# A change to a kernel

A Trainium2 kernel in raw Bass. Each change is traced through the code before it is run; then its result is given, and at the end why.

## The inputs

From the reference program:

~~~python
kernel_name = 'mk_xattn_ffn_d2_seqx_r4_a445f1'
~~~

The reference program's inputs, by name, type and shape:

~~~text
x: float32 [16, 128, 256]
ctx_1024: float32 [16, 128, 256]
mask_BxS2_if1: int32 [16, 128]
L0_xattn_igate_w: float32 [8, 768]
L0_xattn_igate_b: float32 [8]
L0_xattn_fgate_w: float32 [8, 768]
L0_xattn_fgate_b: float32 [8]
L0_xattn_ln_scale: float32 [256]
L0_ffn_w_gate: int32 [768, 256]
L0_ffn_w_up: int32 [768, 256]
L0_ffn_w_down: int32 [256, 768]
L1_xattn_W: float32 [256, 256]
L1_xattn_diagonal: float32 [256]
L1_ffn_w1_w: float32 [1024, 256]
L1_ffn_w1_s: float32 [1024]
L1_ffn_w2_w: float32 [1024, 256]
L1_ffn_w2_s: float32 [1024]
L1_ffn_h1_w: float32 [1024, 1024]
L1_ffn_h1_s: float32 [1024]
L1_ffn_h2_w: float32 [1024, 1024]
L1_ffn_h2_s: float32 [1024]
L1_ffn_w3_w: float32 [256, 1024]
L1_ffn_w3_s: float32 [256]
~~~

## The kernel

This version passes the check below. Parts that the changes do not touch are left out, as marked.

~~~python
from contextlib import ExitStack
import concourse.bass as bass
from concourse import mybir
from concourse.alu_op_type import AluOpType as ALU
ACT = mybir.ActivationFunctionType
F32 = mybir.dt.float32
F32R = mybir.dt.float32r
BF16 = mybir.dt.bfloat16
I32 = mybir.dt.int32
U16 = mybir.dt.uint16
AX = mybir.AxisListType
P = 128
NB, S, D = 16, 128, 256
NH, DH = 8, 32
KD = D // P
Q = 4
G = NB // Q
GT = Q * S
HB = 768
MB = HB // P
HD = 1024
MD = HD // P
VW = DH + 1
PVW = P
UN = 2 * Q
RA = 3 + 3 * Q
MOVES = 16 * 6
MASKED = 1e30
BIG = 3e38
SCALE_B = 1.0 / 127.0
RS_DH = float(DH) ** -0.5
NEG = -10000.0
EXP_ONLY, EXP_AND_LN, SILU = 0, 6, 18
EPS = 1e-6
CONSTS = 16 * 10
W_ALL = 2 * KD * HD + MD * D + 2 * MD * HD
SEC_W1, SEC_W2 = 0, KD * HD
SEC_W3 = 2 * KD * HD
SEC_H1 = SEC_W3 + MD * D
SEC_H2 = SEC_H1 + MD * HD
FLAG_BUFS = 4
FLAG_ITEMS = G * FLAG_BUFS
FLAG_W = W_ALL // FLAG_ITEMS
RING = 2
ITEMS_G = 3 * MD + 2
ROW = 4 * P
class Chain:
    def __init__(self, eng, sem, per, index):
        self.eng, self.sem, self.per, self.base, self.n = eng, sem, per, index * per, 0
    def step(self, ins):
        ins.then_inc(self.sem, 1)
        self.n += 1
    def settle(self):
        self.eng.wait_ge(self.sem, self.base + self.n)
    def settle_apart(self):
        self.settle()
        self.eng.sem_inc(self.sem, 1)
        self.n += 1
    def start_apart(self):
        self.eng.sem_inc(self.sem, 1)
        self.n += 1
    def end(self):
        assert self.n == self.per, (self.n, self.per)
def two_layers(nc, x_in, ctx_in, ctxT_in, mask_in, gw_in, gb_in, lns_in, l0gu_in, l0d_in, xaw_in, diag_in,
# ... lines 65 to 67 left out
    sizes = {F32: 4, F32R: 4, I32: 4, BF16: 2, U16: 2}
    def place(at, name, shape, dt):
        n = sizes[dt]
        for d in shape[1:]:
            n *= d
        t = nc.alloc_sbuf_tensor_at(name, shape, dt, offset=at[0])
        at[0] += (n + 31) // 32 * 32
        return t
    def sem(name):
        return es.enter_context(nc.semaphore(name))
    with es:
# ... lines 79 to 118 left out
        onec = place(base, "onec", [P, 1], F32)
# ... lines 120 to 144 left out
        V = V_row.rearrange("p u q (h w) -> p u q h w", w=VW)
# ... lines 146 to 153 left out
        d1 = [work]
        hA = place(d1, "hA", [P, 2, MD, GT], F32R)
        hBt = place(d1, "hBt", [P, 2, MD, GT], F32R)
        r2 = [max(r1[0], d1[0])]
        r2b = [r2[0] + MD * HD * 4]
        h1 = place([r2[0]], "h1", [P, MD, HD], F32R)
        h2 = place([r2b[0]], "h2", [P, MD, HD], F32R)
        a2 = [r2[0]]
        Qb = place(a2, "Qb", [P, 2, 2, KD, Q, S], F32R)
        kstA = place(a2, "kstA", [P, KD, GT], F32)
        Dt = place(a2, "Dt", [P, 2, Q, S], F32)
        Ct = place(a2, "Ct", [P, 2, Q, S], F32)
        gw = place(a2, "gw", [P, 2, 2 * KD, P], F32R)
        assert a2[0] <= r2b[0]
        a3 = [r2b[0]]
        Rr = place(a3, "Rr", [RA, 2, Q, 2, Q, S], BF16)
        Lr = place(a3, "Lr", [RA, 2, 2, Q, S], BF16)
        gsb = place(a3, "gsb", [2 * NH, GT], F32)
        NR = NH * Q
        gi = place(a3, "gi", [NR, S], F32)
        gf = place(a3, "gf", [NR, S], F32)
        gb = place(a3, "gb", [NR, 2], F32)
        fab = place(a3, "fab", [NR, S], F32)
        fmn = place(a3, "fmn", [NR, S], F32)
        fl = place(a3, "fl", [NR, S], F32)
        one_r = place(a3, "one_r", [NR, S], F32)
        cs = place(a3, "cs", [NR, S], F32)
        Z = place(a3, "Z", [NR, 2, S], F32)
        zr = place(a3, "zr", [NR, 2, S], F32)
        zp = place(a3, "zp", [NR, 3, 2, S], BF16)
        Er = place(a3, "Er", [NR, S], F32)
        b3 = [r2b[0]]
        hB = place(b3, "hB", [P, 2, MB, GT], F32R)
        silB = place(b3, "silB", [P, 2, GT], F32)
        hfB = place(b3, "hfB", [P, 2, GT], F32)
        assert a3[0] <= b3[0]
        ET = place(b3, "ET", [P, 2, NR], F32)
        assert b3[0] <= nc.sbuf_usable_end, b3[0]
        ps = es.enter_context(nc.psum_tensor("ps", [P, 8, GT], F32))
        TR, EX, QK, PV = 0, 2, 4, 6
        GB, UB, OB = 2, 4, 6
        PJ, SCB, ATB = 2, 4, 5
        names = """x_first x_second x_rest ident_ld gw_ld consts mask_ld mask_free hi_ld
            raw_here raw_seen hnm_ready hve_ready lns_ready gw_lo gw_cast const_set mv_ready rstd_ready xn_ready tr_done xhi_done xlo_done x_free
            khi_done klo_done gate_done gate_copied gate_moved ab_ready ln_ready ncs_ready er_ready z_ready
            z_moved er_turned et_ready expo_done d_ready qk_done c_ready pv_done pv_used hstat_ready hrs_ready
            flag_used flag_sums flag_tot flag_ready l0_lo gu_done silu_ready hf_ready hhi_ready hlo_ready
            down_done xA_done xB_done kr_done qr_done krc_done qrc_done sc_done sm_ready al_ready at_done at_ready
            av_done xC_done d_pre d_sil d_h32 d_hi d_lo d_act d_out xD_done
            qb0_set ndiag rrs_ready idb_ready dh_own ot_ready dve_prep dve_a2 dve_unit dve_b centred dve_d pool_own act_own out_done pe_own w_ld h1_ld h2_ld""".split()
        s = {n: sem(n) for n in names}
        qb_ld = [sem(f"qb_ld{i}") for i in range(2)]
        flag_ld = [sem(f"flag_ld{i}") for i in range(FLAG_BUFS)]
        ring_ld = [sem(f"ring_ld{i}") for i in range(RING)]
        ctxT_ld = [sem(f"ctxT_ld{i}") for i in range(2)]
        v_ld = [sem(f"v_ld{i}") for i in range(2)]
        Cts = (Ct, CtB)
        def out_slot(q):
            return ps[:, (OB, OB + 1, UB, UB + 1)[q], 0:D]
        def tr_bank(c):
            return ps[:, TR + c, :]
        def part_made(eng, part):
            if part < 2:
                eng.wait_ge(s["dve_a2"], (6, 8)[part])
            else:
                eng.wait_ge(s["z_ready"], 1)
        def move_rows(sp, u):
            for part in range(3):
                sp.dma_start(Rr[part:part + 1, u, :, :, :, :], zp[:, part, 0, :]).then_inc(s["z_moved"], 16)
                sp.dma_start(Lr[3 + part * Q:3 + part * Q + Q, u, :, :, :], zp[:, part, 1, :])\
                    .then_inc(s["z_moved"], 16)
        block = es.enter_context(nc.Block())
        @block.sync
        def _(sp):
            sp.dma_start(x[:, 0:Q, :], x_in[0:Q].rearrange("b s d -> s b d")).then_inc(s["x_first"], 16)
            sp.dma_start(graw[:, :, :], gw_in).then_inc(s["gw_ld"], 16)
            sp.dma_start(kstA[:, :, :], ctxT_in[:, :, 0:GT]).then_inc(ctxT_ld[0], 16)
            sp.dma_start(idf[:, :], ident_in).then_inc(s["ident_ld"], 16)
            sp.dma_start(gb[:, :], gb_in).then_inc(s["consts"], 16)
            for u in range(2):
                sp.dma_start(Rr[3:RA, u, :, :, :, :], ones_rows_in[3:RA]).then_inc(s["consts"], 16)
                sp.dma_start(Lr[0:3, u, :, :, :], ones_rows_in[0:3, 0]).then_inc(s["consts"], 16)
            sp.dma_start(tri[:, :, :], tri_in).then_inc(s["consts"], 16)
            sp.dma_start(x[:, Q:2 * Q, :], x_in[Q:2 * Q].rearrange("b s d -> s b d")).then_inc(s["x_second"], 16)
            sp.dma_start(lns[:, :], lns_in.partition_broadcast(P)).then_inc(s["consts"], 16)
            sp.dma_start(s3[:, :], s3_in.partition_broadcast(P)).then_inc(s["consts"], 16)
            sp.dma_start(scol[:, :, :], s_cols_in).then_inc(s["consts"], 16)
            sp.dma_start(diag[:, :], diag_in).then_inc(s["consts"], 16)
            sp.wait_ge(s["klo_done"], 1)
            sp.dma_start(kstA[:, :, :], ctxT_in[:, :, GT:2 * GT]).then_inc(ctxT_ld[1], 16)
            def values(g, u):
                for q in range(Q):
                    sp.dma_start(V[:, u, q, 0:NH, 0:DH],
                                 ctx_in[Q * g + q].rearrange("t (h d) -> t h d", d=DH)).then_inc(v_ld[u], 16)
            def queries_in(g, u, q):
                if q == 0:
                    sp.wait_ge(s["xlo_done"], KD * (g + 1))
                    sp.wait_ge(s["xhi_done"], KD * (g + 1))
                sp.wait_ge(s["qk_done"], UN * g + 2 * q + 2)
                for j in range(Q):
                    sp.dma_start(Qb[DH * j:DH * j + DH, q % 2, :, :, j, :].bitcast(F32),
                                 xT[DH * j:DH * j + DH, u, :, :, q * S:(q + 1) * S].bitcast(F32))\
                        .then_inc(qb_ld[q % 2], 16)
            def gates_in(g):
                sp.wait_ge(s["gate_copied"], g + 1)
                sp.dma_start(gi[:, :], gsb[0:NH, :].rearrange("h (q t) -> h q t", q=Q)).then_inc(s["gate_moved"], 16)
                sp.dma_start(gf[:, :], gsb[NH:2 * NH, :].rearrange("h (q t) -> h q t", q=Q))\
                    .then_inc(s["gate_moved"], 16)
            def lead_in(g, u):
                sp.wait_ge(s["z_ready"], g + 1)
                move_rows(sp, u)
                queries_in(g, u, 0)
                queries_in(g, u, 1)
            sp.wait_ge(s["const_set"], 2)
            sp.wait_ge(s["qb0_set"], 1)
            values(0, 0)
            sp.wait_ge(s["gate_copied"], 1)
            sp.dma_start(gi[:, :], gsb[0:NH, :].rearrange("h (q t) -> h q t", q=Q)).then_inc(s["gate_moved"], 16)
            queries_in(0, 0, 0)
            for g in range(2, G):
                sp.dma_start(x[:, Q * g:Q * g + Q, :], x_in[Q * g:Q * g + Q].rearrange("b s d -> s b d"))\
                    .then_inc(s["x_rest"], 16)
            for part in range(3):
                part_made(sp, part)
                sp.dma_start(Rr[part:part + 1, 0, :, :, :, :], zp[:, part, 0, :]).then_inc(s["z_moved"], 16)
            queries_in(0, 0, 1)
            with sp.Fori(0, 2) as i:
                for u in range(2):
                    g = 2 * i + u
                    gn = g + 1 if u == 0 else G // 2
                    with sp.If(i < 1):
                        sp.wait_ge(s["klo_done"], 2 + u)
                        sp.dma_start(kstA[:, :, :], ctxT_in[:, :, (2 + u) * GT:(3 + u) * GT])\
                            .then_inc(ctxT_ld[u], 16)
                    queries_in(g, u, 2)
                    def early():
                        gates_in(gn)
                        sp.wait_ge(s["pv_done"], Q * g + 2)
                        values(gn, 1 - u)
                    if u == 0:
                        early()
                    else:
# ... lines 296 to 331 left out
            def stores(g):
                for q in range(Q):
                    sp.wait_ge(s["xD_done"], Q + Q * g + q + 1)
                    sp.dma_start(out[Q * g + q], x[:, Q * g + q, :]).then_inc(s["out_done"], 16)
            with sp.If(fl_reg > 0):
                sp.wait_ge(s["w_ld"], 48)
                with sp.Fori(0, G) as g:
                    n = 0
                    def block_in(dst, src):
                        nonlocal n
                        if n < RING:
                            sp.wait_ge(s["d_out"], Q * g + 1)
                        else:
                            sp.wait_ge(s["d_pre"], 3 * MD * g + n - RING + 1)
                        sp.dma_start(dst, src).then_inc(ring_ld[n % RING], 16)
                        n += 1
# ... lines 348 to 358 left out
            with sp.Else():
                for g in range(G):
                    stores(g)
            sp.wait_ge(s["out_done"], 16 * NB)
        @block.gpsimd
        def _(pool):
            own = [0]
            def step(ins):
                ins.then_inc(s["pool_own"], 1)
                own[0] += 1
            def settle():
                pool.wait_ge(s["pool_own"], own[0])
            step(nc.gpsimd.memset(mhalf[:, :], -0.5))
            step(nc.gpsimd.memset(gw[:, :, :, :].bitcast(F32), 0.0))
            nc.gpsimd.memset(Qb[:, 0, :, :, :, :].bitcast(F32), 0.0).then_inc(s["qb0_set"], 1)
            nc.gpsimd.memset(V[:, :, :, :, :], 1.0).then_inc(s["const_set"], 1)
            def inv_root(n):
                pool.wait_ge(s["mv_ready"], n + 1)
                nc.gpsimd.tensor_tensor(rstd[:, :], ve[:, :], mhalf[:, :], ALU.pow).then_inc(s["rstd_ready"], 1)
            step(nc.gpsimd.memset(epsD[:, :], 1e-5 * D))
            settle()
            inv_root(0)
            pool.wait_ge(s["gw_ld"], 16)
            step(nc.gpsimd.tensor_tensor(gsum[:, :, :], graw[:, KD:2 * KD, :], graw[:, 2 * KD:3 * KD, :], ALU.add))
            settle()
            W = 2 * NH
            step(nc.gpsimd.tensor_copy(gw[:, 0, 0:KD, 0:W], graw[:, 0:KD, :]))
            step(nc.gpsimd.tensor_copy(gw[:, 0, KD:2 * KD, 0:W], gsum[:, :, :]))
            settle()
            nc.gpsimd.tensor_tensor(gw[:, 1, 0:KD, 0:W], graw[:, 0:KD, :], gw[:, 0, 0:KD, 0:W], ALU.subtract)\
                .then_inc(s["gw_lo"], 1)
            nc.gpsimd.tensor_tensor(gw[:, 1, KD:2 * KD, 0:W], gsum[:, :, :], gw[:, 0, KD:2 * KD, 0:W], ALU.subtract)\
                .then_inc(s["gw_lo"], 1)
            def k_lo(n, kst, u):
                pool.wait_ge(s["khi_done"], n + 1)
                nc.gpsimd.tensor_tensor(kT[:, u, 1, :, :], kst, kT[:, u, 0, :, :], ALU.subtract)\
                    .then_inc(s["klo_done"], 1)
            inv_root(1)
            pool.wait_ge(s["z_moved"], MOVES)
            def pieces(i, u):
                gu = (slice(None), bass.ds(i, 1), u)
                pool.dma_start(l0[:, bass.ds(i, 1), u, :], l0gu_in[gu]).then_inc(s["hi_ld"], 16)
                pool.dma_start(rawgu[:, bass.ds(i, 1), u, :], l0gu_in[gu]).then_inc(s["hi_ld"], 16)
                if u == 0:
                    pool.dma_start(xaw[:, 0, bass.ds(i, 1), :], xaw_in[:, bass.ds(i, 1), :]).then_inc(s["hi_ld"], 16)
                    pool.dma_start(rawx[:, bass.ds(i, 1), :], xaw_in[:, bass.ds(i, 1), :]).then_inc(s["hi_ld"], 16)
                else:
                    m = bass.ds(i * (MB // 2), MB // 2)
                    pool.dma_start(l0d[:, m, :], l0d_in[:, m, :]).then_inc(s["hi_ld"], 16)
                    pool.dma_start(rawd[:, bass.ds(i, 1), :, :].rearrange("p a m w -> p (a m) w"), l0d_in[:, m, :])\
                        .then_inc(s["hi_ld"], 16)
            pieces(0, 0)
            def lows(i):
                nc.gpsimd.tensor_tensor(xaw[:, 1, bass.ds(i, 1), :], rawx[:, bass.ds(i, 1), :],
                                        xaw[:, 0, bass.ds(i, 1), :], ALU.subtract).then_inc(s["l0_lo"], 1)
            def h_root(b, par):
                pool.wait_ge(s["hstat_ready"], b + 1)
                nc.gpsimd.tensor_tensor(hve[:, par:par + 1], hss[:, par:par + 1], epsD[:, 0:1], ALU.add)\
                    .then_inc(s["hve_ready"], 1)
                pool.wait_ge(s["hve_ready"], b + 1)
                nc.gpsimd.tensor_tensor(hrs[:, par:par + 1], hve[:, par:par + 1], mhalf[:, 0:1], ALU.pow)\
                    .then_inc(s["hrs_ready"], 1)
# ... lines 421 to 448 left out
            for k in range(MD):
                pool.dma_start(h1[:, k, :], w_all_in[:, SEC_H1 + k * HD:SEC_H1 + (k + 1) * HD])\
                    .then_inc(s["h1_ld"], 16)
            for g in range(G):
                if 1 <= g < 3:
# ... lines 454 to 459 left out
            pool.dma_start(w1[:, :, :], w_all_in[:, SEC_W1:SEC_W2].rearrange("p (k f) -> p k f", k=KD))\
                .then_inc(s["w_ld"], 16)
            pool.dma_start(w2[:, :, :], w_all_in[:, SEC_W2:SEC_W3].rearrange("p (k f) -> p k f", k=KD))\
                .then_inc(s["w_ld"], 16)
            pool.dma_start(w3[:, :, :], w_all_in[:, SEC_W3:SEC_H1].rearrange("p (k f) -> p k f", k=MD))\
                .then_inc(s["w_ld"], 16)
            with pool.Fori(0, 2) as i:
                for u in range(2):
# ... lines 468 to 470 left out
                    for c in range(MD // G):
                        k = g * (MD // G) + c
                        pool.dma_start(h2[:, bass.ds(k, 1), :], w_all_in[:, bass.ds(k * HD + SEC_H2, HD)])\
                            .then_inc(s["h2_ld"], 16)
                    if u == 0:
                        inv_root(2 * G + g + 2)
# ... lines 477 to 489 left out
        def _(pe):
# ... lines 491 to 495 left out
            def turn_x(n, first=False):
                pe.wait_ge(s["xn_ready"], n + 1)
                if not first:
                    pe.wait_ge(s["xlo_done"], KD * n)
                for c in range(KD):
                    for q in range(Q):
                        last = nc.tensor.transpose(ps[:, TR + c, q * S:(q + 1) * S], xn[:, q, c * P:(c + 1) * P],
                                                   idf[:, :])
                last.then_inc(s["tr_done"], 1)
            def three(o, lhs, rhs, first, last, wait_next=None):
                mm(o, lhs(0), rhs(0), start=first, stop=False)
                mm(o, lhs(0), rhs(1), start=False, stop=False)
                if wait_next:
                    wait_next()
                return mm(o, lhs(1), rhs(0), start=False, stop=last)
            def both(o, lhs, rhs, first, last):
                mm(o, lhs(0), rhs(0), start=first, stop=False)
                return mm(o, lhs(1), rhs(1), start=False, stop=last)
# ... lines 514 to 519 left out
                    if c == 0:
                        pe.wait_ge(s["xlo_done"], KD * (g + 1))
                    if c == KD:
                        pe.wait_ge(s["klo_done"], g + 1)
                    src = (lambda p, c=c: xT[:, u, p, c, :]) if c < KD else (lambda p, c=c: kT[:, u, p, c - KD, :])
                    last = three(bank, lambda p, c=c: gw[:, p, c, :], src, n == 0, n == 2 * KD - 1)
                last.then_inc(s["gate_done"], 1)
            def turn_e(g, bank=TR + 1):
                pe.wait_ge(s["er_ready"], g + 1)
                pe.sem_inc(s["pe_own"], 1)
                nc.tensor.transpose(ps[:, bank, 0:NR], Er[:, :], idf[0:NR, 0:NR]).then_inc(s["er_turned"], 1)
            def expo(g, u, k):
                q, quad = k // 2, k % 2
                n = UN * g + k
                if k == 0:
                    pe.wait_ge(s["z_moved"], MOVES * (g + 1))
                    pe.wait_ge(s["d_ready"], n + 1)
                mm(ps[:, EX + quad, :], Lr[:, u, quad, q, :], Rr[:, u, :, quad, q, :],
                   start=True, stop=False)
                mm(ps[:, EX + quad, :], idb[:, :], tri[:, :, :], start=False, stop=True)\
                    .then_inc(s["expo_done"], 1)
            def qk(g, u, k):
                q, quad = k // 2, k % 2
                n = UN * g + k
                if quad == 0:
                    pe.wait_ge(qb_ld[q % 2], 64 * (2 * g + q // 2 + 1))
                pe.wait_ge(s["c_ready"], n + 1)
                three(ps[:, QK + quad, :], lambda p: kT[:, u, p, quad, q * S:(q + 1) * S],
                      lambda p: Qb[:, q % 2, p, quad, :, :], True, True,
                      (lambda: pe.wait_ge(s["d_ready"], n + 2)) if quad == 0 else None).then_inc(s["qk_done"], 1)
            def pv(b, par, nth, q, next_unit=None):
# ... lines 551 to 562 left out
            def flag_total():
                pe.wait_ge(s["flag_sums"], 1)
                pe.wait_ge(s["xlo_done"], KD * (G + 1))
                mm(ps[0:1, TR, 0:1], fsum[:, 0:1], onec[:, :], start=True, stop=True).then_inc(s["flag_tot"], 1)
            def spin(n, a, b):
                for _ in range(n):
                    mm(ps[:, PV, :], a, b, start=True, stop=True)
            pe.wait_ge(s["qb0_set"], 1)
            spin(16, Qb[:, 0, 0, 0, 0, :], Qb[:, 0, 0, 1, :, :])
            pe.wait_ge(s["ident_ld"], 16)
            turn_x(0, True)
            pe.wait_ge(s["gw_lo"], 2)
            pe.wait_ge(s["idb_ready"], 1)
            gates(0, 0, ctx_first=True)
            spin(11, kT[:, 0, 0, 0, 0:P], kT[:, 0, 0, 1, :])
            turn_x(1)
            pe.wait_ge(s["gate_copied"], 1)
            pe.wait_ge(s["consts"], CONSTS)
            spin(10, kT[:, 0, 0, 0, 0:P], kT[:, 0, 0, 1, :])
            turn_e(0, PV + 1)
# ... lines 583 to 608 left out
                    def ahead():
                        pe.wait_ge(s["gate_copied"], gn + 1)
                        pe.wait_ge(s["et_ready"], gn + 1)
                        turn_x(g + 2 if u == 0 else 3)
# ... lines 613 to 616 left out
            def last_pv():
                pv(NB - 1, 1, 2, Q - 1)
                pe.wait_ge(s["d_ready"], UN * G + 2)
# ... lines 620 to 622 left out
            def rounds(loop, two):
                if loop:
                    with pe.Fori(0, 2) as i:
                        two(i)
                else:
                    for i in range(2):
                        two(i)
            def only_first(loop, i, f):
                if loop:
                    if_more(pe, i, f)
                elif i == 0:
                    f()
            def stage_b(general):
                def up_w(a, c, m):
                    at = slice(m * P, (m + 1) * P)
                    return rawgu[:, a, c, at] if general else l0[:, a, c, at]
                def down_w(k):
                    return rawd[:, k // (MB // 2), k % (MB // 2), :] if general else l0d[:, k, :]
                def seen(view):
                    return view.bitcast(F32) if general else view
                def two(i):
# ... lines 644 to 662 left out
                        def down(q, ks):
                            for k in ks:
                                if q == 0:
                                    pe.wait_ge(s["hlo_ready"], MB * g + k + 3)
                                last = both(out_slot(q),
                                            lambda p: seen(hB[:, p, k, q * S:(q + 1) * S]),
                                            lambda p: down_w(k), k == 0, k == MB - 1)
                            if k == MB - 1:
                                last.then_inc(s["down_done"], 1)
# ... lines 672 to 681 left out
            def keys(g, u):
                pe.wait_ge(s["klo_done"], G + g + 1)
                for m in range(KD):
                    pe.wait_ge(s["qrc_done"], KD * g + m + 1)
                    for c in range(KD):
                        last = three(ps[:, PJ + m, :], lambda p: xaw[:, p, c, m * P:(m + 1) * P],
                                     lambda p: kT[:, u, p, c, :], c == 0, c == KD - 1)
                    last.then_inc(s["kr_done"], 1)
            def queries(g, u):
                pe.wait_ge(s["xlo_done"], KD * (2 * G + g + 1))
                for m in range(KD):
                    pe.wait_ge(s["krc_done"], KD * g + m + 1)
                    for c in range(KD):
                        last = three(ps[:, PJ + m, :], lambda p: xaw[:, p, c, m * P:(m + 1) * P],
                                     lambda p: xT[:, u, p, c, :], c == 0, c == KD - 1)
                    last.then_inc(s["qr_done"], 1)
            def stage_c(loop):
# ... lines 699 to 702 left out
                def flag_total():
                    pe.wait_ge(s["flag_sums"], 2)
                    pe.wait_ge(s["at_ready"], 2)
                    mm(ps[0:1, ATB, 0:1], fsum[:, 1:2], onec[:, :], start=True, stop=True).then_inc(s["flag_tot"], 1)
                def two(i):
                    for u in range(2):
# ... lines 709 to 723 left out
            def scores(g):
                turn_x(2 * G + g + 1)
                pe.wait_ge(s["qrc_done"], KD * g + 2 * KD)
                pe.wait_ge(s["sm_ready"], Q * g + Q)
                for q in range(Q):
                    for c in range(KD):
                        last = mm(ps[:, SCB, q * S:(q + 1) * S], qr[:, c, q * S:(q + 1) * S],
                                  kr[:, c, q * S:(q + 1) * S], start=(c == 0), stop=(c == KD - 1))
                last.then_inc(s["sc_done"], 1)
            def turn_al(g):
                pe.wait_ge(s["at_ready"], g + 1)
                for q in range(Q):
                    pe.wait_ge(s["al_ready"], Q * g + q + 1)
                    last = nc.tensor.transpose(ps[:, ATB, q * S:(q + 1) * S], al[:, q, :], idf[:, :])
                last.then_inc(s["at_done"], 1)
            def weighted(g, u, nth):
                pe.wait_ge(s["at_ready"], g + 2)
                pe.wait_ge(v_ld[u], 16 * Q * nth)
                pe.wait_ge(s["xC_done"], Q * g + 2)
                for q in range(Q):
                    mm(ps[:, OB + q // 2, (q % 2) * D:(q % 2 + 1) * D].rearrange("p (h d) -> p h d", d=DH),
                       alT[:, q, :], V[:, u, q, 0:NH, 0:DH], start=True, stop=True).then_inc(s["av_done"], 1)
            def first_tile(w, bank, m, ks=range(KD)):
                for k in ks:
                    pe.wait_ge(s["xlo_done"], KD * 3 * G + k + 1)
                    last = wide(ps[:, bank + m, :], lambda k, p: w[:, k, m * P:(m + 1) * P],
                                lambda k, p: xT[:, 0, p, k, :], k, KD, False)
                return last
            def last_group_filled():
                pe.wait_ge(s["w_ld"], 48)
                for k in range(KD):
                    for m in range(2):
                        first_tile(w1, 2, m, (k,))
                pe.wait_ge(s["sm_ready"], Q * (G + 1))
                first_tile(w2, 4, 0).then_inc(s["d_pre"], 1)
                turn_al(G - 1)
                weighted(G - 1, 1, 4)
                first_tile(w2, 4, 1).then_inc(s["d_pre"], 1)
            def weights_here():
                pe.wait_ge(s["w_ld"], 48)
                pe.wait_ge(s["h1_ld"], 16 * MD)
                pe.wait_ge(s["h2_ld"], 16 * MD)
            def wide(o, lhs, rhs, k, n_k, general):
                for p in range(2):
                    a, b = lhs(k, p), rhs(k, p)
                    if general:
                        a, b = a.bitcast(F32), b.bitcast(F32)
                    last = mm(o, a, b, start=(k == 0 and p == 0), stop=(k == n_k - 1 and p == 1))
                return last
            def stage_d(general, filled=False):
                weights_here()
                rounds(general, lambda i: two_groups(general, i, filled))
# ... lines 776 to 781 left out
                        def block_wait():
                            if general:
                                pe.wait_ge(ring_ld[item % RING], 16 * ((ITEMS_G // RING) * g + item // RING + 1))
                        def block_free(last, name):
                            nonlocal item
                            last.then_inc(s[name], 1)
                            item += 1
# ... lines 789 to 837 left out
                        def out_part(q, ks):
                            for k in ks:
                                if q == 0:
                                    pe.wait_ge(s["d_lo"], d0 + 2 + 2 * MD + k + 1)
                                if general:
                                    rhs = lambda k, p: ring[:, (item + k // Q) % RING, 2 * (k % Q):2 * (k % Q) + 2, :]
                                else:
                                    rhs = lambda k, p: w3[:, k, :]
                                last = wide(out_slot(q), lambda k, p: src[:, p, k, q * S:(q + 1) * S],
                                            rhs, k, MD, general)
                            if k == MD - 1:
                                last.then_inc(s["d_out"], 1)
# ... lines 850 to 875 left out
        def _(act):
# ... lines 877 to 881 left out
            def x_hi(n, par):
                for c in range(KD):
                    act.wait_ge(s["tr_done"], n + 1)
                    fn(xT[:, par, 0, c, :], tr_bank(c), ACT.Copy).then_inc(s["xhi_done"], 1)
            def k_hi(nth, kst, par):
                act.wait_ge(ctxT_ld[par], 16 * nth)
                fn(kT[:, par, 0, :, :], kst, ACT.Copy).then_inc(s["khi_done"], 1)
            def head_stats(b, par):
                act.wait_ge(s["pv_used"], b + 2)
                flat = hm[:, par, :, :].rearrange("p h d -> p (h d)")
                fn(spill[:, :], flat, ACT.Copy, scale=-1.0 / D, accum_out=hnm[:, par:par + 1])\
                    .then_inc(s["hnm_ready"], 1)
                act.wait_ge(s["hnm_ready"], b + 1)
                fn(spill[:, :], flat, ACT.Square, bias=hnm[:, par:par + 1], accum_out=hss[:, par:par + 1])\
                    .then_inc(s["hstat_ready"], 1)
            def gate_copy(g, bank=TR):
                act.wait_ge(s["gate_done"], g + 1)
                fn(gsb[:, :], ps[0:2 * NH, bank, :], ACT.Copy).then_inc(s["gate_copied"], 1)
            def log_part(g):
                act.wait_ge(s["ab_ready"], g + 1)
                fn(fl[:, :], fab[:, :], ACT.Exp, scale=-1.0).then_inc(s["act_own"], 1)
                act.wait_ge(s["act_own"], g + 1)
                fn(fl[:, :], fl[:, :], ACT.Ln, bias=1.0).then_inc(s["ln_ready"], 1)
            def floor_part(g):
                act.wait_ge(s["ncs_ready"], g + 1)
                fn(Er[:, :], Er[:, :], ACT.Exp).then_inc(s["er_ready"], 1)
            def low_sum(view, to, name, over=None):
                low = view.bitcast(U16).rearrange("p (w a) -> p w a", a=2)[:, :, 0:1]
                fn((view if over is None else over).rearrange("p (w a) -> p w a", a=1), low, ACT.Copy, accum_out=to).then_inc(s[name], 1)
            def table_set(n):
                nc.scalar.add_instruction(mybir.InstLoadActFuncSet(name=nc.get_next_instruction_name(),
                                                                   engine=mybir.EngineType.Activation,
                                                                   act_func_set_id=n))
            def flag_sum():
                act.wait_ge(s["raw_seen"], G + G // 2)
                fn(facc[:, 0:2 * G], facc[:, 0:2 * G], ACT.Copy, accum_out=fsum[:, 0:1]).then_inc(s["flag_sums"], 1)
            table_set(EXP_AND_LN)
            k_hi(1, kstA[:, :, :], 0)
            x_hi(0, 0)
            gate_copy(0, QK)
            act.wait_ge(s["gate_copied"], 1)
            act.dma_start(gf[:, :], gsb[NH:2 * NH, :].rearrange("h (q t) -> h q t", q=Q)).then_inc(s["gate_moved"], 16)
            log_part(0)
            k_hi(1, kstA[:, :, :], 1)
            x_hi(1, 1)
            floor_part(0)
            for part in range(3):
                part_made(act, part)
                act.dma_start(Lr[3 + part * Q:3 + part * Q + Q, 0, :, :, :], zp[:, part, 1, :])\
                    .then_inc(s["z_moved"], 16)
            with act.Fori(0, 2) as i:
                for u in range(2):
                    g = 2 * i + u
                    gn = g + 1 if u == 0 else G // 2
                    more = (lambda f: f()) if u == 0 else (lambda f: if_more(act, i, f))
                    for k in range(UN):
# ... lines 938 to 940 left out
                        act.wait_ge(s["c_ready"], n + 1)
                        fn(Dt[:, quad, :, :], ps[:, EX + quad, :].rearrange("p (j t) -> p j t", j=Q), ACT.Exp,
                           scale=-1.0).then_inc(s["d_ready"], 1)
                        if k == 0:
                            if u == 0:
# ... lines 946 to 982 left out
            def look():
                n, m = seen[0], seen[0] % FLAG_BUFS
                act.wait_ge(flag_ld[m], 16 * (n // FLAG_BUFS + 1))
                low_sum(looked[m][:, :], facc[:, 2 * G + n:2 * G + n + 1], "flag_used")
                seen[0] += 1
            for g in range(G):
                for m in range(MB + 1):
# ... lines 990 to 995 left out
                    if m:
                        act.wait_ge(s["hf_ready"], n + 2)
                        fn(hB[:, 0, m - 1, :], hfB[:, (m - 1) % 2, :], ACT.Copy).then_inc(s["hhi_ready"], 1)
                    if g and m in (1, 3):
                        look()
# ... lines 1001 to 1009 left out
            act.wait_ge(s["flag_used"], FLAG_ITEMS + FLAG_BUFS)
            fn(facc[:, 2 * G:], facc[:, 2 * G:], ACT.Copy, accum_out=fsum[:, 1:2]).then_inc(s["flag_sums"], 1)
            def relu_keys(g):
                for m in range(KD):
                    act.wait_ge(s["kr_done"], KD * g + m + 1)
                    fn(kr[:, m, :], ps[:, PJ + m, :], ACT.Relu).then_inc(s["krc_done"], 1)
            table_set(EXP_ONLY)
            act.wait_ge(s["down_done"], NB)
# ... lines 1018 to 1031 left out
            with act.Fori(0, 2) as i:
                for u in range(2):
# ... lines 1034 to 1037 left out
                    for m in range(MD + 1):
# ... lines 1039 to 1043 left out
                        if m:
                            act.wait_ge(s["d_h32"], MD * g + m + 2)
                            if m == 1 and u == 0:
                                act.wait_ge(s["av_done"], NB + 2 * Q)
                            fn(dst[:, 0, m - 1, :], h32[:, (m - 1) % 2, :], ACT.Copy).then_inc(s["d_hi"], 1)
                    for idx in range(MD, 3 * MD):
                        m, L = idx % MD, idx // MD
# ... lines 1051 to 1061 left out
        def _(dve):
# ... lines 1063 to 1076 left out
            def x_stats(n, b0):
                ch = Chain(dve, s["dve_prep"], 2 * Q + 1, n)
                for q in range(Q):
                    ch.step(v.bn_stats(st6[:, q, :], x[:, b0 + q, :]))
                ch.settle_apart()
                for q in range(Q):
                    ch.step(v.bn_aggr(mv[:, q, :], st6[:, q, :]))
                ch.settle()
                ch.end()
                v.tensor_scalar(ve[:, :], mv[:, :, 1], 1e-5, None, ALU.add).then_inc(s["mv_ready"], 1)
            def x_norm(n, b0):
                dve.wait_ge(s["rstd_ready"], n + 1)
                for q in range(Q):
                    last = v.tensor_scalar(xn[:, q, :], x[:, b0 + q, :], mv[:, q, 0:1], rstd[:, q:q + 1],
                                           ALU.subtract, ALU.mult)
                last.then_inc(s["xn_ready"], 1)
            def x_lo(n, par):
                for c in range(KD):
                    dve.wait_ge(s["xhi_done"], KD * n + c + 1)
                    v.tensor_tensor(xT[:, par, 1, c, :], tr_bank(c), xT[:, par, 0, c, :], ALU.subtract)\
                        .then_inc(s["xlo_done"], 1)
            def k_lo(n, par):
                dve.wait_ge(s["khi_done"], n + 1)
                v.tensor_tensor(kT[:, par, 1, :, :], kstA[:, :, :], kT[:, par, 0, :, :], ALU.subtract)\
                    .then_inc(s["klo_done"], 1)
            A2 = 8
            def gate_a(g):
                dve.wait_ge(s["gate_moved"], 32 * (g + 1))
                ch = Chain(dve, s["dve_a2"], A2, g)
                ch.step(v.tensor_scalar(fmn[:, :], gf[:, :], gb[:, 1:2], None, ALU.add))
                ch.settle()
                v.scalar_tensor_tensor(out=fab[:, :], in0=fmn[:, :], scalar=-1.0, in1=fmn[:, :], op0=ALU.mult,
                                       op1=ALU.max).then_inc(s["ab_ready"], 1)
                return ch
# ... lines 1111 to 1124 left out
            def gate_c(g, ch):
                ch.step(v.tensor_copy(zp[:, 0, :, :], Z[:, :, :]))
                ch.settle()
                ch.step(v.tensor_tensor(zr[:, :, :], Z[:, :, :], zp[:, 0, :, :], ALU.subtract))
                ch.settle()
                ch.step(v.tensor_copy(zp[:, 1, :, :], zr[:, :, :]))
                ch.settle()
                v.tensor_tensor(zp[:, 2, :, :], zr[:, :, :], zp[:, 1, :, :], ALU.subtract).then_inc(s["z_ready"], 1)
                ch.end()
            def floor_copy(g, par, bank=TR + 1):
                dve.wait_ge(s["er_turned"], g + 1)
                v.tensor_scalar(ET[:, par, :], ps[:, bank, 0:NR], EPS, None, ALU.add).then_inc(s["et_ready"], 1)
            def weigh(g, k):
                n, q, quad = UN * g + k, k // 2, k % 2
                dve.wait_ge(s["d_ready"], n + 3)
                dve.wait_ge(s["qk_done"], n + 5)
                dve.wait_ge(s["pv_done"], Q * g + q + 1)
                v.scalar_tensor_tensor(out=Cts[q % 2][:, quad, :, :].rearrange("p j t -> p (j t)"),
                                       in0=ps[:, QK + quad, :], scalar=RS_DH,
                                       in1=Dt[:, quad, :, :].rearrange("p j t -> p (j t)"),
                                       op0=ALU.mult, op1=ALU.mult).then_inc(s["c_ready"], 1)
            def centre(b, par):
                h = hm[:, par, :, :].rearrange("p h d -> p (h d)")
                dve.wait_ge(s["lns_ready"], 1)
                dve.wait_ge(s["hrs_ready"], b + 1)
                v.scalar_tensor_tensor(out=h, in0=h, scalar=hnm[:, par:par + 1], in1=lns[:, :],
                                       op0=ALU.add, op1=ALU.mult).then_inc(s["centred"], 1)
            def add_on(b, par):
                dve.wait_ge(s["centred"], b + 1)
                v.scalar_tensor_tensor(out=x[:, b, :], in0=hm[:, par, :, :].rearrange("p h d -> p (h d)"),
                                       scalar=hrs[:, par:par + 1], in1=x[:, b, :],
                                       op0=ALU.mult, op1=ALU.add).then_inc(s["xA_done"], 1)
            def head_norm(b, q):
                centre(b, q % 2)
                add_on(b, q % 2)
            def finish(b, par, q, norm=False):
                if norm:
                    centre(b - 1, (q - 1) % 2)
                ch = Chain(dve, s["dve_unit"], 4, b)
                pvb = ps[:, PV:PV + 2, 0:Q * PVW].rearrange("p a (j w) -> p a j w", j=Q)
                floor = ET[:, par, :].rearrange("p (j a q) -> p a j q", a=2, q=Q)[:, :, :, q]
# ... lines 1166 to 1169 left out
                if norm:
                    add_on(b - 1, (q - 1) % 2)
                ch.settle()
                ch.step(v.tensor_tensor(den[:, 1, :, :], den[:, 0, :, :], den[:, 1, :, :], ALU.max))
                ch.settle()
                ch.step(v.reciprocal(den[:, 2, :, :], den[:, 1, :, :]))
                ch.settle()
                v.tensor_tensor(hm[:, q % 2, :, :].rearrange("p (a j) d -> p a j d", a=2), pvb[:, :, :, 0:DH],
                                den[:, 2, :, :].rearrange("p a (j o) -> p a j o", o=1).to_broadcast([P, 2, Q, DH]),
                                ALU.mult).then_inc(s["pv_used"], 1)
                ch.end()
            def flag_one():
                dve.wait_ge(s["flag_tot"], 1)
                v.tensor_scalar(fint[:, 0:1], ps[0:1, TR, 0:1], 0.0, None, ALU.is_gt).then_inc(s["flag_ready"], 1)
            v.memset(one_r[:, :], 1.0)
            v.memset(onec[:, :], 1.0)
            v.memset(facc[:, :], 0.0)
            v.memset(Qb[:, 1, :, :, :, :].bitcast(F32), 0.0).then_inc(s["const_set"], 1)
            dve.wait_ge(s["x_first"], 16)
            x_stats(0, 0)
            x_norm(0, 0)
            dve.wait_ge(s["ident_ld"], 16)
            v.tensor_copy(idb[:, :], idf[:, :]).then_inc(s["idb_ready"], 1)
            k_lo(0, 0)
            x_lo(0, 0)
            dve.wait_ge(s["x_second"], 16)
            x_stats(1, Q)
            x_norm(1, Q)
            dve.wait_ge(s["consts"], CONSTS)
            v.tensor_scalar(diag[:, :], diag[:, :], -1.0, None, ALU.mult).then_inc(s["ndiag"], 1)
            ch = gate_a(0)
            gate_b(0, ch)
# ... lines 1202 to 1221 left out
                            def close():
                                finish(last, 1 - u, Q - 1, norm=True)
# ... lines 1224 to 1286 left out
            dve.wait_ge(s["xB_done"], NB + Q)
            dve.wait_ge(s["ndiag"], 1)
            def mask(g):
                dve.wait_ge(s["mask_ld"], 16 * (g + 1))
                v.tensor_scalar(mf[:, :, :], mk[:, :, :], NEG, -NEG, ALU.mult, ALU.add).then_inc(s["mask_free"], 1)
            def add_values(g):
                dve.wait_ge(s["rrs_ready"], g + 1)
                for q in range(Q):
                    b = Q * g + q
                    if q % 2 == 0:
                        dve.wait_ge(s["av_done"], b + 2 * Q + 2)
                    v.scalar_tensor_tensor(out=x[:, b, :], in0=ps[:, OB + q // 2, (q % 2) * D:(q % 2 + 1) * D],
                                           scalar=rrs[:, q:q + 1],
                                           in1=x[:, b, :], op0=ALU.mult, op1=ALU.add).then_inc(s["xC_done"], 1)
            def flag_two():
                dve.wait_ge(s["flag_tot"], 2)
                v.tensor_scalar(fint[:, 1:2], ps[0:1, ATB, 0:1], 0.0, None, ALU.is_gt).then_inc(s["flag_ready"], 1)
            def scale_queries(g):
                for m in range(KD):
                    dve.wait_ge(s["qr_done"], KD * g + m + 1)
                    v.tensor_scalar(qr[:, m, :], ps[:, PJ + m, :], 0.0, diag[:, m:m + 1], ALU.max, ALU.mult)\
                        .then_inc(s["qrc_done"], 1)
            scale_queries(0)
            mask(0)
            with dve.Fori(0, 2) as i:
                for u in range(2):
# ... lines 1313 to 1320 left out
                    dve.sem_inc(s["dve_d"], 1)
# ... lines 1322 to 1337 left out
                    more(lambda: mask(gn))
                    v.reciprocal(rrs[:, :], rsm[:, :]).then_inc(s["rrs_ready"], 1)
                    more(lambda: add_values(g))
            for i in range(2):
                for u in range(2):
# ... lines 1343 to 1359 left out
                    for idx in range(MD, 3 * MD):
# ... lines 1361 to 1374 left out
                        dve.wait_ge(s["d_act"], d0 + idx + 3)
                        v.tensor_copy(dst[:, 0, m, :], h32[:, m % 2, :]).then_inc(s["dh_own"], 1)
                        dve.wait_ge(s["dh_own"], 2 * MD * g + idx - MD + 1)
                        v.tensor_tensor(dst[:, 1, m, :], h32[:, m % 2, :], dst[:, 0, m, :], ALU.subtract)\
                            .then_inc(s["d_lo"], 1)
                    for q in range(Q):
# ... lines 1381 to 1383 left out
                        v.tensor_tensor(ot[:, q % 2, :], out_slot(q), s3[:, :], ALU.mult)\
                            .then_inc(s["ot_ready"], 1)
                        dve.wait_ge(s["ot_ready"], b + 1)
                        v.tensor_tensor(x[:, b, :], x[:, b, :], ot[:, q % 2, :], ALU.add).then_inc(s["xD_done"], 1)
def if_later(eng, i, f):
    with eng.If(i > 0):
        f()
def if_more(eng, i, f):
    with eng.If(i < 1):
        f()
def kernel(x, ctx_1024, mask_BxS2_if1, L0_xattn_igate_w, L0_xattn_igate_b, L0_xattn_fgate_w, L0_xattn_fgate_b,
# ... lines 1395 to 1400 left out
    def rows(w):
        t = np.asarray(w).T
        return np.ascontiguousarray(t.reshape(t.shape[0] // P, P, t.shape[1]).transpose(1, 0, 2))
    def cols(v):
        return np.asarray(v).reshape(-1, P).T
# ... lines 1406 to 1444 left out
    args = {k: nc.dram_tensor(k, a.shape, mybir.dt.from_np(a.dtype), kind="ExternalInput").ap()
            for k, a in arrays.items()}
    args["out"] = nc.dram_tensor("out", (NB, S, D), F32, kind="ExternalOutput").ap()
# ... lines 1448 to 1451 left out
~~~

## The check

Each version is built for the chip and then run in the instruction-level simulator with its race detector on. The run must end, and the outputs must be finite and agree with the reference within bounds. A version can fail by a data race, a semaphore race, a deadlock, NaN or inf, wrong values, a read of memory that it has not written, or a refusal by the build. The simulator fills memory that was never written with NaN and refuses most reads of bytes that still belong to an earlier tile.

## Change 1, to the kernel above

~~~diff
--- before.py
+++ after.py
@@ -32,7 +32,7 @@
 NEG = -10000.0
 EXP_ONLY, EXP_AND_LN, SILU = 0, 6, 18
 EPS = 1e-6
-CONSTS = 16 * 10
+CONSTS = 16 * 6
 W_ALL = 2 * KD * HD + MD * D + 2 * MD * HD
 SEC_W1, SEC_W2 = 0, KD * HD
 SEC_W3 = 2 * KD * HD
@@ -166,8 +166,8 @@
         gw = place(a2, "gw", [P, 2, 2 * KD, P], F32R)
         assert a2[0] <= r2b[0]
         a3 = [r2b[0]]
-        Rr = place(a3, "Rr", [RA, 2, Q, 2, Q, S], BF16)
-        Lr = place(a3, "Lr", [RA, 2, 2, Q, S], BF16)
+        Rr = place(a3, "Rr", [P, 2, Q, 2, Q, S], BF16)
+        Lr = place(a3, "Lr", [P, 2, 2, Q, S], BF16)
         gsb = place(a3, "gsb", [2 * NH, GT], F32)
         NR = NH * Q
         gi = place(a3, "gi", [NR, S], F32)
@@ -200,7 +200,7 @@
             flag_used flag_sums flag_tot flag_ready l0_lo gu_done silu_ready hf_ready hhi_ready hlo_ready
             down_done xA_done xB_done kr_done qr_done krc_done qrc_done sc_done sm_ready al_ready at_done at_ready
             av_done xC_done d_pre d_sil d_h32 d_hi d_lo d_act d_out xD_done
-            qb0_set ndiag rrs_ready idb_ready dh_own ot_ready dve_prep dve_a2 dve_unit dve_b centred dve_d pool_own act_own out_done pe_own w_ld h1_ld h2_ld""".split()
+            qb0_set ndiag rrs_ready idb_ready rows_zero0 rows_zero1 rows_ld onec_set dh_own ot_ready dve_prep dve_a2 dve_unit dve_b centred dve_d pool_own act_own out_done pe_own w_ld h1_ld h2_ld""".split()
         s = {n: sem(n) for n in names}
         qb_ld = [sem(f"qb_ld{i}") for i in range(2)]
         flag_ld = [sem(f"flag_ld{i}") for i in range(FLAG_BUFS)]
@@ -230,11 +230,13 @@
             sp.dma_start(kstA[:, :, :], ctxT_in[:, :, 0:GT]).then_inc(ctxT_ld[0], 16)
             sp.dma_start(idf[:, :], ident_in).then_inc(s["ident_ld"], 16)
             sp.dma_start(gb[:, :], gb_in).then_inc(s["consts"], 16)
-            for u in range(2):
-                sp.dma_start(Rr[3:RA, u, :, :, :, :], ones_rows_in[3:RA]).then_inc(s["consts"], 16)
-                sp.dma_start(Lr[0:3, u, :, :, :], ones_rows_in[0:3, 0]).then_inc(s["consts"], 16)
+            def constant_rows(u):
+                sp.wait_ge(s[f"rows_zero{u}"], 2)
+                sp.dma_start(Rr[3:RA, u, :, :, :, :], ones_rows_in[3:RA]).then_inc(s["rows_ld"], 16)
+                sp.dma_start(Lr[0:3, u, :, :, :], ones_rows_in[0:3, 0]).then_inc(s["rows_ld"], 16)
             sp.dma_start(tri[:, :, :], tri_in).then_inc(s["consts"], 16)
             sp.dma_start(x[:, Q:2 * Q, :], x_in[Q:2 * Q].rearrange("b s d -> s b d")).then_inc(s["x_second"], 16)
+            constant_rows(0)
             sp.dma_start(lns[:, :], lns_in.partition_broadcast(P)).then_inc(s["consts"], 16)
             sp.dma_start(s3[:, :], s3_in.partition_broadcast(P)).then_inc(s["consts"], 16)
             sp.dma_start(scol[:, :, :], s_cols_in).then_inc(s["consts"], 16)
@@ -277,6 +279,7 @@
                 part_made(sp, part)
                 sp.dma_start(Rr[part:part + 1, 0, :, :, :, :], zp[:, part, 0, :]).then_inc(s["z_moved"], 16)
             queries_in(0, 0, 1)
+            constant_rows(1)
             with sp.Fori(0, 2) as i:
                 for u in range(2):
                     g = 2 * i + u
@@ -389,6 +392,8 @@
                 .then_inc(s["gw_lo"], 1)
             nc.gpsimd.tensor_tensor(gw[:, 1, KD:2 * KD, 0:W], gsum[:, :, :], gw[:, 0, KD:2 * KD, 0:W], ALU.subtract)\
                 .then_inc(s["gw_lo"], 1)
+            nc.gpsimd.memset(Rr[:, 1, :, :, :, :].bitcast(F32), 0.0).then_inc(s["rows_zero1"], 1)
+            nc.gpsimd.memset(Lr[:, 1, :, :, :].bitcast(F32), 0.0).then_inc(s["rows_zero1"], 1)
             def k_lo(n, kst, u):
                 pool.wait_ge(s["khi_done"], n + 1)
                 nc.gpsimd.tensor_tensor(kT[:, u, 1, :, :], kst, kT[:, u, 0, :, :], ALU.subtract)\
@@ -532,6 +537,7 @@
                 q, quad = k // 2, k % 2
                 n = UN * g + k
                 if k == 0:
+                    pe.wait_ge(s["rows_ld"], 32 * (u + 1))
                     pe.wait_ge(s["z_moved"], MOVES * (g + 1))
                     pe.wait_ge(s["d_ready"], n + 1)
                 mm(ps[:, EX + quad, :], Lr[:, u, quad, q, :], Rr[:, u, :, quad, q, :],
@@ -916,6 +922,12 @@
                 act.wait_ge(s["raw_seen"], G + G // 2)
                 fn(facc[:, 0:2 * G], facc[:, 0:2 * G], ACT.Copy, accum_out=fsum[:, 0:1]).then_inc(s["flag_sums"], 1)
             table_set(EXP_AND_LN)
+            act.wait_ge(s["onec_set"], 1)
+            for view in (Rr[:, 0, :, :, :, :].rearrange("p j a q t -> p (j a q t)"),
+                         Lr[:, 0, :, :, :].rearrange("p a q t -> p (a q t)")):
+                words = view.bitcast(F32)
+                fn(words, onec[:, :].to_broadcast([P, words.shape[1]]), ACT.Copy, scale=0.0)\
+                    .then_inc(s["rows_zero0"], 1)
             k_hi(1, kstA[:, :, :], 0)
             x_hi(0, 0)
             gate_copy(0, QK)
@@ -1182,7 +1194,7 @@
                 dve.wait_ge(s["flag_tot"], 1)
                 v.tensor_scalar(fint[:, 0:1], ps[0:1, TR, 0:1], 0.0, None, ALU.is_gt).then_inc(s["flag_ready"], 1)
             v.memset(one_r[:, :], 1.0)
-            v.memset(onec[:, :], 1.0)
+            v.memset(onec[:, :], 1.0).then_inc(s["onec_set"], 1)
             v.memset(facc[:, :], 0.0)
             v.memset(Qb[:, 1, :, :, :, :].bitcast(F32), 0.0).then_inc(s["const_set"], 1)
             dve.wait_ge(s["x_first"], 16)
~~~

### Trace

1. The diff, in its order:
   - `CONSTS` goes from 160 to 96.
   - `Rr` and `Lr` go from `RA` = 15 partitions to 128.
   - Semaphores `rows_zero0`, `rows_zero1`, `rows_ld` and `onec_set` are added.
   - SP: the four constant-row DMAs move into `constant_rows(u)`. Each call waits for `rows_zero{u}` >= 2 and issues two DMAs that increment `rows_ld`. The call for u=0 follows the `x_second` load; the call for u=1 follows `queries_in(0, 0, 1)`.
   - Pool: two memsets of the u=1 halves, after `gw_lo`.
   - PE: `expo` at k == 0 waits for `rows_ld` >= 32*(u+1).
   - ACT: two `Copy` activations with scale 0 clear the u=0 halves after `onec_set`.
   - DVE: the `onec` memset increments `onec_set`.

2. Does 96 match the remaining `consts` increments? They are `gb`, `tri`, `lns`, `s3`, `scol` and `diag`: six DMAs of 16, so 96. The old total was these six plus four row loads, 160. Both printed waits use `CONSTS` as the complete total, so the count closes.

3. Space: per partition `Rr` has 2*4*2*4*128 = 8192 bf16, 16384 bytes; `Lr` has 2*2*4*128 = 2048 bf16, 4096 bytes. `place` multiplies only `shape[1:]`, so offsets do not move. `h1` takes 8*1024*4 = 32768 bytes from `r2[0]` and ends at `r2b[0]`, where `Rr` begins. `hB` and `h2` share the later bytes as full 128-partition tensors, so the bytes in partitions 15 to 127 were already claimed by later stages. Size does not grow.

4. Operands of the ACT clearing: the `Rr` view is 4096 bf16, bitcast to 2048 fp32 words; the `Lr` view is 1024 bf16, 512 words. Both are SBUF outputs. The source is `onec`, a [P, 1] column broadcast along the free dimension. 1.0 * 0.0 is zero, and a zero word is two bf16 zeros. `Copy` is a filler function in every table set, as the Trainium skill states for cheap functions, and the table is loaded first. `onec` is written by DVE's second memset, and ACT waits for `onec_set` >= 1. No unwritten read here.

5. The Pool memsets: `Rr[:, 1]` and `Lr[:, 1]` are SBUF, with even element offsets, so fp32 alignment holds. The two memsets write different bytes, both from partition 0, and no other Pool compute instruction reads or writes them, so here its cores need no mutual order. The two completions bring `rows_zero1` to 2, and SP waits for exactly that.

6. Does every one of the 128 contracted rows hold a finite value in `expo`? `Rr` rows 0 to 2 come from `zp` moves, rows 3 to 14 from `ones_rows_in`, rows 15 to 127 from clearing. `Lr` rows 0 to 2 come from the constant DMA, rows 3 to 14 from `zp`, the rest from clearing. Extra products are 0*0, so values are intended to be unchanged.

7. Can a clearing overwrite a later row DMA? For u=0, SP waits for `rows_zero0` >= 2 before its constant rows and before its later `Rr` moves. The ACT-issued `Lr[3 + part * Q...]` DMAs need more: an activation does not finish merely because a DMA is issued later. The chain is SP's wait, then SP's `gi` DMA, then `gate_moved` >= 32 in `gate_a`, then `dve_a2`, then ACT's `part_made`. This orders them. For u=1, `move_rows(sp, 1)` is reached only after `constant_rows(1)`, whose wait covers both memsets. Closed.

8. Can these waits deadlock? DVE's `onec` memset precedes its printed waits for inputs; ACT needs only `onec_set` to clear u=0; SP can then issue `lns`, `diag` and the other constants. Pool reaches the u=1 memsets after `mv_ready` and `gw_ld`, whose sources (`x_first`, `graw`) SP issued first. No cycle appears.

9. When are the u=1 row DMAs issued relative to PE's first `expo`? `queries_in(0, 0, 1)` waits for `qk_done` >= 8*0 + 2*1 + 2 = 4. `queries_in(0, 0, 0)` waits for 2 before it loads the `Qb` that the first `qk` requires, so `qk_done` carries an initial offset. `weigh` at n = 0 waits for `qk_done` >= 5, the first result above an offset of 4. The offset's setting line is left out. The q = 1 wait for 4 is thus met without a completed `qk`, and `constant_rows(1)` does not need the first `expo` to have run.

10. Which increments can satisfy PE's first `rows_ld` wait? For u = 0 the threshold is 32. `constant_rows(0)` supplies two DMAs of 16; `constant_rows(1)` supplies two more of 16 on the same semaphore. With all complete the value is 64, as the u = 1 wait requires. On the second outer trip the value stays 64.

11. Is the value 32 tied to the u=0 pair? SP does not wait for `rows_ld` between the calls. Its only intervening row-related wait is `rows_zero1`, which says Pool finished clearing. `part_made` shows that `zp` is made, and the `xlo_done`, `xhi_done` and `qk_done` waits concern queries; none consumes a completion of the u=0 row DMAs. The `consts` wait no longer includes them either, since that hunk removed them from its count.

12. Does issuing both pairs from SP close the gap? The Trainium skill's DMA page states that completion is not FIFO per issuing engine, and that two DMAs in flight sharing one semaphore can let a threshold pass before the earlier one has landed. By the counts alone, the u=0 `Rr` DMA gives 16, the u=1 `Lr` DMA gives 16, and PE's wait for 32 is met without the u=0 `Lr` DMA's 16. `z_moved` >= 96 counts DMAs of other rows and does not order these increments.

13. Does a later line keep the u=1 pair back until PE's wait for 32 has passed? Nothing printed between the calls depends on `expo_done`, `d_ready` of the first exponent, or any later product of it. So different increments can meet the same wait, and the u=1 increments are unordered with it. The u=1 wait for 64 is the complete sum and is sound.

14. Weighing: space, operands, clearing order and counts hold. The fault is the cumulative `rows_ld` used for two pairs of DMAs with no wait for `rows_ld` between them. In actual timing the early pair will very likely land long before, so values would probably agree; but the ambiguity of the wait exists on every schedule and is what a race detector examines. A data race on `Lr[0:3, 0]` ranks second. The forecast is a semaphore race at the u=0 `rows_ld` wait.

Verdict before the run: it fails with a semaphore race (chance of passing: 22 in 100).

### Result

The version failed with a semaphore race.

~~~text
SemaphoreRace: SP (I-188) increments semaphore 183:rows_ld from 32 to 48 and is not ordered after PE (I-11836)'s wait for it >= 32, which can be met by SP (I-151) (incremented it to 16), SP (I-152) (incremented it to 32) and also by SP (I-152) (incremented it to 32) and this update: on hardware the wait may pass after either.
~~~

## Trying a fix

Steps 10 to 13 found it: PE's wait for `rows_ld` >= 32 counts I-151 and I-152, while SP's I-188, 32 to 48, belongs to `constant_rows(1)` and follows neither. Each pair needs its own count; separate semaphores give it without another SP wait.

~~~diff
--- before.py
+++ after.py
@@ -201,5 +201,5 @@
             down_done xA_done xB_done kr_done qr_done krc_done qrc_done sc_done sm_ready al_ready at_done at_ready
             av_done xC_done d_pre d_sil d_h32 d_hi d_lo d_act d_out xD_done
-            qb0_set ndiag rrs_ready idb_ready rows_zero0 rows_zero1 rows_ld onec_set dh_own ot_ready dve_prep dve_a2 dve_unit dve_b centred dve_d pool_own act_own out_done pe_own w_ld h1_ld h2_ld""".split()
+            qb0_set ndiag rrs_ready idb_ready rows_zero0 rows_zero1 rows_ld0 rows_ld1 onec_set dh_own ot_ready dve_prep dve_a2 dve_unit dve_b centred dve_d pool_own act_own out_done pe_own w_ld h1_ld h2_ld""".split()
         s = {n: sem(n) for n in names}
         qb_ld = [sem(f"qb_ld{i}") for i in range(2)]
@@ -233,6 +233,6 @@
             def constant_rows(u):
                 sp.wait_ge(s[f"rows_zero{u}"], 2)
-                sp.dma_start(Rr[3:RA, u, :, :, :, :], ones_rows_in[3:RA]).then_inc(s["rows_ld"], 16)
-                sp.dma_start(Lr[0:3, u, :, :, :], ones_rows_in[0:3, 0]).then_inc(s["rows_ld"], 16)
+                sp.dma_start(Rr[3:RA, u, :, :, :, :], ones_rows_in[3:RA]).then_inc(s[f"rows_ld{u}"], 16)
+                sp.dma_start(Lr[0:3, u, :, :, :], ones_rows_in[0:3, 0]).then_inc(s[f"rows_ld{u}"], 16)
             sp.dma_start(tri[:, :, :], tri_in).then_inc(s["consts"], 16)
             sp.dma_start(x[:, Q:2 * Q, :], x_in[Q:2 * Q].rearrange("b s d -> s b d")).then_inc(s["x_second"], 16)
@@ -538,5 +538,5 @@
                 n = UN * g + k
                 if k == 0:
-                    pe.wait_ge(s["rows_ld"], 32 * (u + 1))
+                    pe.wait_ge(s[f"rows_ld{u}"], 32)
                     pe.wait_ge(s["z_moved"], MOVES * (g + 1))
                     pe.wait_ge(s["d_ready"], n + 1)
~~~

Each semaphore now receives exactly two increments of 16, so 32 means that both row loads of that half have landed, and the other half cannot fill the count. Later rounds find 32 still standing. The patch adds one semaphore, and the message's index 183 leaves room below 256. The remaining risk is a second race that the first one hid, for instance around the clearings or in left-out lines; the printed orderings look closed, so passing is likely. Chance of passing: 86 in 100.

The patched version passed the check.

The run confirms that one `rows_ld` semaphore per half, awaited at 32, removes the reported race, and it shows no further fault behind it in the simulator; the patched version was not run on a chip. The patch cures the fault: it gives up no part of the change and adds no SP wait, for one more semaphore. The printed clearings need no like mending, since `rows_zero0` and `rows_zero1` were already apart.

## Why change 1 failed

The deciding rule is in the Trainium skill's DMA page: only a DMA's full count says that its data has landed, and another DMA in flight on the same semaphore can fill a partial total. An increment that a wait does not count is safe when it is ordered after the wait, or after the increments that the wait counted; the u=1 row loads were ordered after neither.

In the kernel before the change the four row loads counted on `consts`, and both printed waits on it await all 160, so no increment was left uncounted.

By the message, on hardware the wait may pass after either set of increments. None of the waits between the two calls is on `rows_ld`.

The trace in hindsight. Steps 10 to 13 decided it. Step 12's ordering uses a complete 16 from a u=1 DMA; less suffices, since increments of several unfinished DMAs add up on one semaphore.

The recounts hold: `CONSTS` is 6 × 16 = 96 against 10 × 16 = 160, `Rr` takes 16384 bytes and `Lr` 4096 per partition, and the ACT views hold 2048 and 512 fp32 words. Step 9's initial offset of `qk_done` rests on left-out lines.

The patched version passed with the clearing, the widened tensors and the new `CONSTS` unchanged, so the check finds no fault in them.

To carry over. When a wait counts only some of the increments that its semaphore receives, check that each of the others is ordered after the wait or after the increments it counts. Otherwise add that order, or give each group its own semaphore and wait for its full sum.
